# A change to a kernel

A Trainium2 kernel in Tile for eight cores. Each change is traced through the code before it is run; then its result is given, and at the end why.

## The inputs

From the reference program:

~~~python
kernel_name = 'mk_xattn_ffn_d1_seqx_r4_1e96a1'
~~~

The reference program's inputs, by name, type and shape, before any split over the cores:

~~~text
x: bfloat16 [4, 512, 256]
ctx_1024: bfloat16 [4, 512, 256]
L0_xattn_Wq: bfloat16 [256, 256]
L0_xattn_Wk: bfloat16 [256, 256]
L0_xattn_Wv: bfloat16 [256, 256]
L0_ffn_router_w: bfloat16 [256, 64]
L0_ffn_router_b: bfloat16 [64]
L0_ffn_w1: bfloat16 [64, 256, 64]
L0_ffn_b1: bfloat16 [64, 64]
L0_ffn_w2: bfloat16 [64, 64, 256]
L0_ffn_b2: bfloat16 [64, 256]
L0_ffn_sw1: bfloat16 [2, 256, 512]
L0_ffn_sb1: bfloat16 [2, 512]
L0_ffn_sw2: bfloat16 [2, 512, 256]
L0_ffn_sb2: bfloat16 [2, 256]
~~~

## The kernel

This version passes the check below.

~~~python
import numpy as np
import ml_dtypes
import concourse.bass as bass
import concourse.tile as tile
from concourse import mybir
from concourse.masks import make_identity
BF = mybir.dt.bfloat16
F32 = mybir.dt.float32
ALU = mybir.AluOpType
ACTF = mybir.ActivationFunctionType
ET = mybir.EngineType
GROUPS = [list(range(8))]
def input_shard_spec():
    return {
        "x": (("core_a", "core_b"), "hbm", None),
        "ctx_1024": (("core_a", "core_b"), None, None),
    }
def _tables():
    i = np.arange(128)
    vec = (2.0 * i + 0.4 * 256) / (1.4 * 256)
    freq = 1.0 / 10000.0 ** (i / 128.0)
    gamma = 0.96875
    def cs(pos, sign):
        amp = gamma ** (sign * pos)[:, None] * vec[None, :] ** (sign * pos / 512.0)[:, None]
        ang = pos[:, None] * freq[None, :]
        return amp * np.cos(ang), amp * np.sin(ang)
    pos = np.arange(256.0)
    cq, sq = cs(pos, 1.0)
    ck, sk = cs(pos, -1.0)
    ca, sa = cs(pos - 256.0, -1.0)
    base = np.concatenate([ck.T, sk.T, cq.T, sq.T], axis=1)
    nat = lambda a: a.reshape(2, 128, 128).transpose(1, 0, 2).reshape(128, 256)
    far = np.concatenate([nat(ca), nat(sa), nat(-sa)], axis=1)
    far = np.stack([np.zeros_like(far), far])
    bf = ml_dtypes.bfloat16
    return base.astype(bf), far.astype(bf)
def kernel(tc, ins, outs):
    nc = tc.nc
    out = outs[0]
    base_np, far_np = _tables()
    base_d = nc.inline_tensor(base_np, name="cbase")
    far_d = nc.inline_tensor(far_np, name="cfar")
    x, ctx = ins["x"], ins["ctx_1024"]
    V, S, G, PE = nc.vector, nc.scalar, nc.gpsimd, nc.tensor
    from contextlib import ExitStack
    with ExitStack() as es:
        sb = es.enter_context(tc.sbuf_pool(name="sb", bufs=1))
        pp = es.enter_context(tc.tile_pool(name="pp", bufs=8, space=bass.MemoryType.PSUM))
        def T(shape, dt, name):
            return sb.tile(shape, dt, name=name)
        def P(shape, dt, name):
            return pp.tile(shape, dt, name=name, tag="ps")
        ctxA = T([128, 2, 256], BF, "ctxA")
        ctxB = T([128, 2, 256], BF, "ctxB")
        wk = T([128, 2, 256], BF, "wk")
        wq = T([128, 2, 256], BF, "wq")
        wv = T([128, 2, 257], BF, "wv")
        xt = T([128, 2, 256], BF, "xt")
        tab = T([128, 4, 256], BF, "tab")
        far = T([128, 3, 256], BF, "far")
        rw = T([128, 2, 64], BF, "rw")
        rb = T([1, 64], BF, "rb")
        b1 = T([128, 2, 16], BF, "b1")
        sb1 = T([128, 8], BF, "sb1")
        b2 = T([128, 2, 256], BF, "b2")
        sb2 = T([2, 256], BF, "sb2")
        sw1 = T([128, 2, 2, 512], BF, "sw1")
        sw2 = T([128, 8, 256], BF, "sw2")
        w1 = [T([128, 2, 32, 64], BF, f"w1{g}") for g in range(2)]
        w2 = [T([128, 16, 256], BF, f"w2{g}") for g in range(2)]
        tokv = lambda a: a.rearrange("(t p) d -> p t d", p=128)
        sp = nc.sync
        with tc.manual_schedule(engines={ET.SP}):
            sp.dma_start(out=ctxA[:], in_=tokv(ctx[0, 0:256, :]))
            sp.dma_start(out=wk[:], in_=tokv(ins["L0_xattn_Wk"][:, :]))
            half = sp.snap(sp.partition_id() % 2)
            sp.dma_start(out=ctxB[:], in_=tokv(ctx[0, bass.ds(half * 256, 256), :]))
            sp.dma_start(out=far[:].rearrange("p a b -> p (a b)"),
                         in_=far_d[bass.ds(half, 1), :, :].rearrange("a p c -> (a p) c"))
            sp.dma_start(out=wv[:, :, 0:256], in_=tokv(ins["L0_xattn_Wv"][:, :]))
            for s in range(2):
                sp.dma_start(out=sw1[:, :, s], in_=ins["L0_ffn_sw1"][s].rearrange("(p k) h -> p k h", p=128))
            sp.dma_start(out=rw[:], in_=ins["L0_ffn_router_w"].rearrange("(p k) e -> p k e", p=128))
            sp.dma_start(out=rb[:], in_=ins["L0_ffn_router_b"].rearrange("(a e) -> a e", a=1))
            sp.dma_start(out=sb1[:], in_=ins["L0_ffn_sb1"].rearrange("s (p j) -> (s p) j", j=8))
            w1v = ins["L0_ffn_w1"].rearrange("e (p k) h -> p k e h", p=128)
            b1v = ins["L0_ffn_b1"].rearrange("e (s j) -> (e s) j", j=16)
            w2v = ins["L0_ffn_w2"].rearrange("e (s j) d -> (e s) j d", j=16)
            b2v = ins["L0_ffn_b2"]
            for c in range(2):
                sp.dma_start(out=w1[0][:, c], in_=w1v[:, c, 0:32])
            for g in range(2):
                sp.dma_start(out=b1[:, g], in_=b1v[g * 128:(g + 1) * 128])
            sp.dma_start(out=sw2[:], in_=ins["L0_ffn_sw2"].rearrange("s (p j) d -> (s p) j d", j=8))
            sp.dma_start(out=sb2[:], in_=ins["L0_ffn_sb2"][:, :])
            sp.dma_start(out=w2[0][:], in_=w2v[0:128])
            for g in range(2):
                sp.dma_start(out=b2[:, g], in_=b2v[g * 32:(g + 1) * 32, :].unsqueeze(1).to_broadcast([32, 4, 256]))
            for c in range(2):
                sp.dma_start(out=w1[1][:, c], in_=w1v[:, c, 32:64])
            sp.dma_start(out=w2[1][:], in_=w2v[128:256])
        ident = T([128, 128], BF, "ident")
        make_identity(nc, ident[:])
        tri = T([128, 128], BF, "tri")
        G.memset(tri[:], 1.0)
        G.affine_select(out=tri[:], in_=tri[:], compare_op=ALU.is_ge, fill=0.0, base=0, pattern=[[1, 128]],
                        channel_multiplier=-1)
        with tc.manual_schedule(engines={ET.PE, ET.Activation, ET.DVE}):
            S.dma_start(out=xt[:], in_=tokv(x[0]))
            S.dma_start(out=wq[:], in_=tokv(ins["L0_xattn_Wq"][:, :]))
            S.dma_start(out=tab[:].rearrange("p a n -> p (a n)"), in_=base_d[:, :])
            avg = T([128, 128], BF, "avg")
            V.memset(avg[:], 1.0 / 256)
            ones = T([2, 128], BF, "ones")
            V.memset(ones[:], 1.0)
            eps = T([128, 1], F32, "eps")
            V.memset(eps[:], 1e-5)
            scr = T([128, 1], F32, "scr")
            S.activation(scr[:], eps[:], ACTF.Sqrt)
            def transposed(src, name):
                ps = P([128, 2, 256], BF, "ps_" + name)
                for t in range(2):
                    for c in range(2):
                        PE.transpose(ps[:, c, t * 128:(t + 1) * 128], src(t, c), ident[:])
                return ps
            def flat(t):
                return lambda a, c: t[:, a, c * 128:(c + 1) * 128]
            psCA = transposed(flat(ctxA), "ca")
            psX = transposed(flat(xt), "x")
            ctxAT = T([128, 2, 256], BF, "ctxAT")
            xT = T([128, 2, 256], BF, "xT")
            ctxBT = T([128, 2, 256], BF, "ctxBT")
            V.tensor_copy(ctxAT[:], psCA[:])
            V.tensor_copy(xT[:], psX[:])
            psA = P([128, 2, 256], F32, "psA")
            for t in range(2):
                for c in range(2):
                    PE.matmul(psA[:, t], lhsT=ctxAT[:, c, t * 128:(t + 1) * 128], rhs=wk[:, c], start=(c == 0), stop=(c == 1))
            psCB = transposed(flat(ctxB), "cb")
            kAs = T([128, 2, 2, 128], BF, "kAs")
            S.copy(kAs[:].rearrange("p e t i -> p t i e"), psA[:].rearrange("p t (i e) -> p t i e", e=2))
            V.tensor_copy(ctxBT[:], psCB[:])
            psM = P([128, 256], F32, "psM")
            for c in range(2):
                PE.matmul(psM[:], lhsT=avg[:], rhs=wq[:, c], start=(c == 0), stop=(c == 1))
            wqc = T([128, 2, 256], BF, "wqc")
            V.tensor_tensor(wqc[:], wq[:], psM[:].unsqueeze(1).to_broadcast([128, 2, 256]), ALU.subtract)
            def project(w, srcT, name):
                ps = P([128, 2, 256], F32, "ps_" + name)
                for eo in range(2):
                    for c in range(2):
                        PE.matmul(ps[:, eo], lhsT=w[:, c, eo::2], rhs=srcT[:, c], start=(c == 0), stop=(c == 1))
                o = T([128, 2, 256], BF, name + "s")
                S.copy(o[:], ps[:])
                return o
            def rotate(o, tb, name):
                t1 = T([128, 2, 256], BF, name + "t1")
                t2 = T([128, 2, 256], BF, name + "t2")
                r = T([128, 2, 256], BF, name + "r")
                V.tensor_tensor(t1[:], o[:], tab[:, tb:tb + 1].to_broadcast([128, 2, 256]), ALU.mult)
                V.tensor_tensor(t2[:], o[:], tab[:, tb + 1:tb + 2].to_broadcast([128, 2, 256]), ALU.mult)
                V.tensor_tensor(r[:, 0], t1[:, 0], t2[:, 1], ALU.subtract)
                V.tensor_tensor(r[:, 1], t1[:, 1], t2[:, 0], ALU.add)
                return r
            kBs = project(wk, ctxBT, "kB")
            a1 = T([128, 2, 2, 128], BF, "a1")
            a2 = T([128, 2, 2, 128], BF, "a2")
            fl = lambda t: t[:].rearrange("p e t i -> p e (t i)")
            V.tensor_tensor(fl(a1), fl(kAs), far[:, 0:1].to_broadcast([128, 2, 256]), ALU.mult)
            V.tensor_tensor(fl(a2), fl(kAs), far[:, 1:3], ALU.mult)
            qs = project(wqc, xT, "q")
            psTT = [P([128, 256], F32, f"psTT{cb}") for cb in range(2)]
            for cb in range(2):
                cs = slice(cb * 128, (cb + 1) * 128)
                for t in range(2):
                    PE.matmul(psTT[cb][:].rearrange("p (e i) -> p e i", e=2), lhsT=ctxA[:, t, cs], rhs=a1[:, :, t], start=(t == 0), stop=False)
                for t in range(2):
                    PE.matmul(psTT[cb][:, 0:128], lhsT=ctxA[:, t, cs], rhs=a2[:, 1, t], start=False, stop=False)
                    PE.matmul(psTT[cb][:, 128:256], lhsT=ctxA[:, t, cs], rhs=a2[:, 0, t], start=False, stop=(t == 1))
            TT = T([128, 2, 256], BF, "TT")
            for cb in range(2):
                S.copy(TT[:, cb], psTT[cb][:])
            kBr = rotate(kBs, 0, "kB")
            wvm = T([128, 2], F32, "wvm")
            V.tensor_reduce(wvm[:], wv[:, :, 0:256], mybir.AxisListType.X, ALU.add)
            V.tensor_scalar(wv[:, :, 256], wvm[:], 1.0 / 256, None, ALU.mult)
            psV = [P([128, 257], F32, f"psV{t}") for t in range(2)]
            for t in range(2):
                for c in range(2):
                    PE.matmul(psV[t][:], lhsT=ctxBT[:, c, t * 128:(t + 1) * 128], rhs=wv[:, c], start=(c == 0), stop=(c == 1))
            Vs = T([128, 2, 257], BF, "Vs")
            qr = rotate(qs, 2, "q")
            psTV = [P([128, 257], F32, f"psTV{eo}") for eo in range(2)]
            TV = T([128, 2, 257], BF, "TV")
            for eo in range(2):
                for cb in range(2):
                    PE.matmul(psTV[eo][:], lhsT=TT[:, cb, eo * 128:(eo + 1) * 128], rhs=wv[:, cb], start=(cb == 0), stop=(cb == 1))
            for t in range(2):
                S.copy(Vs[:, t], psV[t][:])
            for eo in range(2):
                S.copy(TV[:, eo], psTV[eo][:])
            psS = [P([128, 256], F32, "psS0"), P([128, 128], F32, "psS1")]
            for kt in range(2):
                for eo in range(2):
                    PE.matmul(psS[kt][:], lhsT=kBr[:, eo, kt * 128:(kt + 1) * 128], rhs=qr[:, eo, kt * 128:],
                              start=(eo == 0), stop=(eo == 1))
            sc = [T([128, 256], BF, "sc0"), T([128, 128], BF, "sc1")]
            V.tensor_tensor(sc[0][:, 0:128], psS[0][:, 0:128], tri[:], ALU.mult)
            V.tensor_tensor(sc[1][:], psS[1][:], tri[:], ALU.mult)
            S.copy(sc[0][:, 128:], psS[0][:, 128:])
            st = T([128, 2, 6], F32, "st")
            mv = T([128, 2, 2], F32, "mv")
            sd = T([128, 2], F32, "sd")
            rs1 = T([128, 2], F32, "rs1")
            nrs1 = T([128, 2], F32, "nrs1")
            nmx = T([128, 2], F32, "nmx")
            for t in range(2):
                V.bn_stats(st[:, t], xt[:, t])
            for t in range(2):
                V.bn_aggr(mv[:, t], st[:, t])
            S.activation(sd[:], mv[:, :, 1], ACTF.Sqrt, bias=eps[:])
            V.reciprocal(rs1[:], sd[:])
            V.tensor_scalar(nrs1[:], rs1[:], -1.0, None, ALU.mult)
            V.tensor_scalar(nmx[:], mv[:, :, 0], -1.0, None, ALU.mult)
            x1 = [T([128, 256], F32, f"x1{t}") for t in range(2)]
            hn = [T([128, 256], BF, f"hn{t}") for t in range(2)]
            nm = [T([128, 1], F32, f"nm{t}") for t in range(2)]
            ss = [T([128, 1], F32, f"ss{t}") for t in range(2)]
            s2 = [T([128, 1], F32, f"s2{t}") for t in range(2)]
            r2 = [T([128, 1], F32, f"r2{t}") for t in range(2)]
            sq = T([128, 256], F32, "sq")
            psO = [P([128, 257], F32, f"psO{t}") for t in range(2)]
            for t in range(2):
                ts = slice(t * 128, (t + 1) * 128)
                PE.matmul(psO[t][:], lhsT=sc[0][:, ts], rhs=Vs[:, 0], start=True, stop=False)
                if t == 1:
                    PE.matmul(psO[t][:], lhsT=sc[1][:], rhs=Vs[:, 1], start=False, stop=False)
                for eo in range(2):
                    PE.matmul(psO[t][:], lhsT=qr[:, eo, ts], rhs=TV[:, eo], start=False, stop=(eo == 1))
            for t in range(2):
                V.tensor_scalar(nm[t][:], psO[t][:, 256:257], nrs1[:, t:t + 1], nmx[:, t:t + 1], ALU.mult, ALU.add)
                V.scalar_tensor_tensor(x1[t][:], psO[t][:, 0:256], rs1[:, t:t + 1], xt[:, t], ALU.mult, ALU.add)
                S.activation(sq[:], x1[t][:], ACTF.Square, bias=nm[t][:], accum_out=ss[t][:])
                S.activation(s2[t][:], ss[t][:], ACTF.Sqrt, scale=1.0 / 256, bias=eps[:])
            psH = P([128, 2, 256], BF, "psHT")
            for t in range(2):
                V.reciprocal(r2[t][:], s2[t][:])
                V.tensor_scalar(hn[t][:], x1[t][:], nm[t][:], r2[t][:], ALU.add, ALU.mult)
                for c in range(2):
                    PE.transpose(psH[:, c, t * 128:(t + 1) * 128], hn[t][:, c::2], ident[:])
            S.activation(scr[:], eps[:], ACTF.Silu)
            hT = T([128, 2, 256], BF, "hT")
            V.tensor_copy(hT[:], psH[:])
            psR = P([128, 2, 64], F32, "psR")
            for t in range(2):
                PE.matmul(psR[:, t], lhsT=ones[0:1, :], rhs=rb[:], start=True, stop=False)
                for c in range(2):
                    PE.matmul(psR[:, t], lhsT=hT[:, c, t * 128:(t + 1) * 128], rhs=rw[:, c], start=False, stop=(c == 1))
            m8 = T([128, 2, 8], F32, "m8")
            hm = T([128, 2], F32, "hm")
            th = T([128, 2, 64], F32, "th")
            den = T([128, 2, 64], F32, "den")
            ex = T([128, 2, 64], F32, "ex")
            em = T([128, 2, 64], F32, "em")
            ssum = T([128, 2], F32, "ssum")
            rsum = T([128, 2], F32, "rsum")
            b1f = T([128, 40], F32, "b1f")
            V.tensor_copy(b1f[:, 0:8], sb1[:])
            V.tensor_copy(b1f[:, 8:40], b1[:].rearrange("p g j -> p (g j)"))
            for t in range(2):
                V.max(m8[:, t], psR[:, t])
            V.tensor_scalar(hm[:], m8[:, :, 0], -0.5, None, ALU.mult)
            for t in range(2):
                S.activation(th[:, t], psR[:, t], ACTF.Tanh, bias=hm[:, t:t + 1], scale=0.5)
            V.tensor_scalar(den[:], th[:], -1.0, 1.0, ALU.mult, ALU.add)
            V.reciprocal(den[:], den[:])
            V.scalar_tensor_tensor(ex[:], th[:], 1.0, den[:], ALU.add, ALU.mult)
            for t in range(2):
                V.scalar_tensor_tensor(em[:, t], psR[:, t], m8[:, t, 7:8], ex[:, t], ALU.is_ge, ALU.mult,
                                       accum_out=ssum[:, t:t + 1])
            V.reciprocal(rsum[:], ssum[:])
            cwr = [T([128, 64, 4], BF, f"cwr{t}") for t in range(2)]
            for t in range(2):
                V.tensor_scalar(cwr[t][:], em[:, t].unsqueeze(2).to_broadcast([128, 64, 4]), rsum[:, t:t + 1], None, ALU.mult)
            gate = T([128, 2, 256], BF, "gate")
            acc = [P([128, 256], F32, f"acc{t}") for t in range(2)]
            act = [T([128, 2, 256], BF, f"act{p}") for p in range(20)]
            actg = [None] * 4 + [T([128, 2, 256], BF, f"actg{p}") for p in range(4, 20)]
            sw1f = sw1[:].rearrange("p k s (m j) -> p k (s m) j", j=8)
            w1f = [w[:].rearrange("p k e (s j) -> p k (e s) j", j=16) for w in w1]
            def up(pair):
                ps = P([128, 2, 256], F32, "psE")
                for i in range(2):
                    ch = 2 * pair + i
                    r = ch - 8
                    for c in range(2):
                        lhs = sw1f[:, c, :, ch] if ch < 8 else w1f[r // 16][:, c, :, r % 16]
                        PE.matmul(ps[:, i], lhsT=lhs, rhs=hT[:, c], start=(c == 0), stop=(c == 1))
                for i in range(2):
                    S.activation(act[pair][:, i], ps[:, i], ACTF.Silu, bias=b1f[:, 2 * pair + i:2 * pair + i + 1])
            def gating(pair):
                g = (2 * pair - 8) // 16
                V.tensor_tensor(actg[pair][:], act[pair][:], gate[:, g:g + 1].to_broadcast([128, 2, 256]), ALU.mult)
            first = [True, True]
            def down(t, pair):
                ts = slice(t * 128, (t + 1) * 128)
                for i in range(2):
                    ch = 2 * pair + i
                    r = ch - 8
                    a = act[pair] if ch < 8 else actg[pair]
                    w = sw2[:, ch] if ch < 8 else w2[r // 16][:, r % 16]
                    PE.matmul(acc[t][:], lhsT=a[:, i, ts], rhs=w, start=first[t], stop=False)
                    first[t] = False
            def gates():
                psG = P([128, 2, 256], BF, "psG")
                for g in range(2):
                    for t in range(2):
                        PE.transpose(psG[:, g, t * 128:(t + 1) * 128],
                                     cwr[t][:, 32 * g:32 * g + 32].rearrange("p a b -> p (a b)"), ident[:])
                V.tensor_copy(gate[:], psG[:])
                V.tensor_scalar(b2[:], b2[:], 0.25, None, ALU.mult)
            for p in range(4):
                up(p)
            up(4); down(0, 0); down(1, 0); up(5); down(0, 1); down(1, 1)
            gates()
            gating(4)
            up(6); down(0, 2); down(1, 2)
            gating(5)
            up(7); down(0, 3); down(1, 3)
            gating(6)
            nxt0, nxt1 = 4, 4
            for p in range(8, 20):
                up(p)
                gating(p - 1)
                down(0, nxt0); nxt0 += 1
                if p < 15:
                    down(1, nxt1); nxt1 += 1
            gating(19)
            fin = T([128, 2, 256], BF, "fin")
            every = [T([128, 8, 256], BF, f"every{t}") for t in range(2)]
            outv = out[:, :, :].flatten().rearrange("(r t p d) -> t p r d", r=8, t=2, p=128)
            def finish(t):
                PE.matmul(acc[t][:], lhsT=ones[:], rhs=sb2[:], start=False, stop=False)
                for g in range(2):
                    PE.matmul(acc[t][:], lhsT=gate[:, g, t * 128:(t + 1) * 128], rhs=b2[:, g], start=False, stop=(g == 1))
                V.tensor_tensor(fin[:, t], acc[t][:], x1[t][:], ALU.add)
            with tc.collective(replica_groups=GROUPS, shared_outs=[e[:] for e in every], sems=2) as cc:
                for t in range(2):
                    while t == 0 and nxt0 < 20:
                        down(0, nxt0); nxt0 += 1
                    while t == 1 and nxt1 < 20:
                        down(1, nxt1); nxt1 += 1
                    finish(t)
                    inc = cc.remote_dma_broadcast_einops(every[t][:], fin[:, t], remote_sem=cc.sems[t], repeat="R p f -> S p R f")
                for t in range(2):
                    cc.wait_inc(cc.sems[t], inc, acquire=[every[t][:]])
            for t in range(2):
                nc.sync.dma_start(out=outv[t], in_=every[t][:])
~~~

## The check

Each version is built for the chip and then run in the instruction-level simulator with its race detector on. The run must end, and the outputs must be finite and agree with the reference within bounds. A version can fail by a data race, a semaphore race, a deadlock, NaN or inf, wrong values, a read of memory that it has not written, or a refusal by the build. The simulator fills memory that was never written with NaN and refuses most reads of bytes that still belong to an earlier tile. Tile gives a tile its slot at its first write; tiles of one tag take their slots in the order in which the code first writes them, while other ready work may be reordered; a deadlock over slots is found when the kernel is built. The race detector takes semaphore waits and drains, with what follows from them, as order. Queue order serves between TensorE's matmuls and transposes, except in the row-tile case below; on another engine it does not order a compute instruction's write after an earlier compute instruction's read, whatever the distance. It also counts as data races, when nothing orders them, two engines on one PSUM bank and 32-partition quadrant, reads included; two matmuls from different row tiles of one tiling mode into one bank and quadrant; and two Pool instructions in which different Q7 cores both read or both write the same 16 partitions, the cores being counted from each operand's start partition. A wait on an engine's compute instruction covers its earlier compute instructions. Most reads of SBUF or PSUM bytes last written under another tensor's name are refused, padding included.

## Change 1, to the kernel above

~~~diff
--- before.py
+++ after.py
@@ -9,6 +9,9 @@
 ALU = mybir.AluOpType
 ACTF = mybir.ActivationFunctionType
 ET = mybir.EngineType
+WARM0 = [512] * 6
+WARM1 = [512] * 6
+WARM2 = [128]
 GROUPS = [list(range(8))]
 def input_shard_spec():
     return {
@@ -45,7 +48,8 @@
     from contextlib import ExitStack
     with ExitStack() as es:
         sb = es.enter_context(tc.sbuf_pool(name="sb", bufs=1))
-        pp = es.enter_context(tc.tile_pool(name="pp", bufs=8, space=bass.MemoryType.PSUM))
+        pp = es.enter_context(tc.tile_pool(name="pp", bufs=7, space=bass.MemoryType.PSUM))
+        pw = es.enter_context(tc.tile_pool(name="pw", bufs=1, space=bass.MemoryType.PSUM))
         def T(shape, dt, name):
             return sb.tile(shape, dt, name=name)
         def P(shape, dt, name):
@@ -54,9 +58,9 @@
         ctxB = T([128, 2, 256], BF, "ctxB")
         wk = T([128, 2, 256], BF, "wk")
         wq = T([128, 2, 256], BF, "wq")
-        wv = T([128, 2, 257], BF, "wv")
+        wv = T([128, 2, 256], BF, "wv")
         xt = T([128, 2, 256], BF, "xt")
-        tab = T([128, 4, 256], BF, "tab")
+        tab = T([128, 5, 256], BF, "tab")
         far = T([128, 3, 256], BF, "far")
         rw = T([128, 2, 64], BF, "rw")
         rb = T([1, 64], BF, "rb")
@@ -72,12 +76,11 @@
         sp = nc.sync
         with tc.manual_schedule(engines={ET.SP}):
             sp.dma_start(out=ctxA[:], in_=tokv(ctx[0, 0:256, :]))
-            sp.dma_start(out=wk[:], in_=tokv(ins["L0_xattn_Wk"][:, :]))
             half = sp.snap(sp.partition_id() % 2)
             sp.dma_start(out=ctxB[:], in_=tokv(ctx[0, bass.ds(half * 256, 256), :]))
             sp.dma_start(out=far[:].rearrange("p a b -> p (a b)"),
                          in_=far_d[bass.ds(half, 1), :, :].rearrange("a p c -> (a p) c"))
-            sp.dma_start(out=wv[:, :, 0:256], in_=tokv(ins["L0_xattn_Wv"][:, :]))
+            sp.dma_start(out=wv[:], in_=tokv(ins["L0_xattn_Wv"][:, :]))
             for s in range(2):
                 sp.dma_start(out=sw1[:, :, s], in_=ins["L0_ffn_sw1"][s].rearrange("(p k) h -> p k h", p=128))
             sp.dma_start(out=rw[:], in_=ins["L0_ffn_router_w"].rearrange("(p k) e -> p k e", p=128))
@@ -92,31 +95,41 @@
             for g in range(2):
                 sp.dma_start(out=b1[:, g], in_=b1v[g * 128:(g + 1) * 128])
             sp.dma_start(out=sw2[:], in_=ins["L0_ffn_sw2"].rearrange("s (p j) d -> (s p) j d", j=8))
+            sp.dma_start(out=w2[0][:], in_=w2v[0:128])
             sp.dma_start(out=sb2[:], in_=ins["L0_ffn_sb2"][:, :])
-            sp.dma_start(out=w2[0][:], in_=w2v[0:128])
             for g in range(2):
                 sp.dma_start(out=b2[:, g], in_=b2v[g * 32:(g + 1) * 32, :].unsqueeze(1).to_broadcast([32, 4, 256]))
             for c in range(2):
                 sp.dma_start(out=w1[1][:, c], in_=w1v[:, c, 32:64])
             sp.dma_start(out=w2[1][:], in_=w2v[128:256])
+        wz = T([128, 512], BF, "wz")
+        G.memset(wz[:], 0.0)
         ident = T([128, 128], BF, "ident")
         make_identity(nc, ident[:])
+        cen = T([128, 2, 128], BF, "cen")
+        G.memset(cen[:, 1], -1.0 / 256)
+        G.tensor_tensor(cen[:, 0], ident[:], cen[:, 1], ALU.add)
         tri = T([128, 128], BF, "tri")
         G.memset(tri[:], 1.0)
         G.affine_select(out=tri[:], in_=tri[:], compare_op=ALU.is_ge, fill=0.0, base=0, pattern=[[1, 128]],
                         channel_multiplier=-1)
+        G.tensor_scalar(tab[:, 4], tab[:, 3], -1.0, None, ALU.mult)
         with tc.manual_schedule(engines={ET.PE, ET.Activation, ET.DVE}):
             S.dma_start(out=xt[:], in_=tokv(x[0]))
+            S.dma_start(out=wk[:], in_=tokv(ins["L0_xattn_Wk"][:, :]))
             S.dma_start(out=wq[:], in_=tokv(ins["L0_xattn_Wq"][:, :]))
-            S.dma_start(out=tab[:].rearrange("p a n -> p (a n)"), in_=base_d[:, :])
-            avg = T([128, 128], BF, "avg")
-            V.memset(avg[:], 1.0 / 256)
+            S.dma_start(out=tab[:, 0:2].rearrange("p a n -> p (a n)"), in_=base_d[:, 0:512])
+            S.dma_start(out=tab[:, 2:4].rearrange("p a n -> p (a n)"), in_=base_d[:, 512:1024])
             ones = T([2, 128], BF, "ones")
             V.memset(ones[:], 1.0)
             eps = T([128, 1], F32, "eps")
             V.memset(eps[:], 1e-5)
             scr = T([128, 1], F32, "scr")
             S.activation(scr[:], eps[:], ACTF.Sqrt)
+            psW = pw.tile([128, 512], F32, name="psW")
+            def warm(*ns):
+                for n in ns:
+                    PE.matmul(psW[:, 0:n], lhsT=wz[:, 0:128], rhs=wz[:, 0:n], start=True, stop=True)
             def transposed(src, name):
                 ps = P([128, 2, 256], BF, "ps_" + name)
                 for t in range(2):
@@ -125,26 +138,36 @@
                 return ps
             def flat(t):
                 return lambda a, c: t[:, a, c * 128:(c + 1) * 128]
-            psCA = transposed(flat(ctxA), "ca")
-            psX = transposed(flat(xt), "x")
             ctxAT = T([128, 2, 256], BF, "ctxAT")
             xT = T([128, 2, 256], BF, "xT")
             ctxBT = T([128, 2, 256], BF, "ctxBT")
+            warm(*WARM0)
+            psCA = transposed(flat(ctxA), "ca")
             V.tensor_copy(ctxAT[:], psCA[:])
+            psX = transposed(flat(xt), "x")
             V.tensor_copy(xT[:], psX[:])
             psA = P([128, 2, 256], F32, "psA")
             for t in range(2):
                 for c in range(2):
                     PE.matmul(psA[:, t], lhsT=ctxAT[:, c, t * 128:(t + 1) * 128], rhs=wk[:, c], start=(c == 0), stop=(c == 1))
-            psCB = transposed(flat(ctxB), "cb")
             kAs = T([128, 2, 2, 128], BF, "kAs")
             S.copy(kAs[:].rearrange("p e t i -> p t i e"), psA[:].rearrange("p t (i e) -> p t i e", e=2))
+            st = T([128, 2, 6], F32, "st")
+            mv = T([128, 2, 2], F32, "mv")
+            sd = T([128, 2], F32, "sd")
+            rs1 = T([128, 2], F32, "rs1")
+            for t in range(2):
+                V.bn_stats(st[:, t], xt[:, t])
+            for t in range(2):
+                V.bn_aggr(mv[:, t], st[:, t])
+            psM = P([128, 2, 256], F32, "psM")
+            for co in range(2):
+                for ci in range(2):
+                    PE.matmul(psM[:, co], lhsT=cen[:, 0 if ci == co else 1], rhs=wq[:, ci], start=(ci == 0), stop=(ci == 1))
+            wqc = T([128, 2, 256], BF, "wqc")
+            S.copy(wqc[:], psM[:])
+            psCB = transposed(flat(ctxB), "cb")
             V.tensor_copy(ctxBT[:], psCB[:])
-            psM = P([128, 256], F32, "psM")
-            for c in range(2):
-                PE.matmul(psM[:], lhsT=avg[:], rhs=wq[:, c], start=(c == 0), stop=(c == 1))
-            wqc = T([128, 2, 256], BF, "wqc")
-            V.tensor_tensor(wqc[:], wq[:], psM[:].unsqueeze(1).to_broadcast([128, 2, 256]), ALU.subtract)
             def project(w, srcT, name):
                 ps = P([128, 2, 256], F32, "ps_" + name)
                 for eo in range(2):
@@ -153,15 +176,6 @@
                 o = T([128, 2, 256], BF, name + "s")
                 S.copy(o[:], ps[:])
                 return o
-            def rotate(o, tb, name):
-                t1 = T([128, 2, 256], BF, name + "t1")
-                t2 = T([128, 2, 256], BF, name + "t2")
-                r = T([128, 2, 256], BF, name + "r")
-                V.tensor_tensor(t1[:], o[:], tab[:, tb:tb + 1].to_broadcast([128, 2, 256]), ALU.mult)
-                V.tensor_tensor(t2[:], o[:], tab[:, tb + 1:tb + 2].to_broadcast([128, 2, 256]), ALU.mult)
-                V.tensor_tensor(r[:, 0], t1[:, 0], t2[:, 1], ALU.subtract)
-                V.tensor_tensor(r[:, 1], t1[:, 1], t2[:, 0], ALU.add)
-                return r
             kBs = project(wk, ctxBT, "kB")
             a1 = T([128, 2, 2, 128], BF, "a1")
             a2 = T([128, 2, 2, 128], BF, "a2")
@@ -169,88 +183,87 @@
             V.tensor_tensor(fl(a1), fl(kAs), far[:, 0:1].to_broadcast([128, 2, 256]), ALU.mult)
             V.tensor_tensor(fl(a2), fl(kAs), far[:, 1:3], ALU.mult)
             qs = project(wqc, xT, "q")
-            psTT = [P([128, 256], F32, f"psTT{cb}") for cb in range(2)]
+            psTT = P([128, 2, 256], F32, "psTT")
             for cb in range(2):
                 cs = slice(cb * 128, (cb + 1) * 128)
                 for t in range(2):
-                    PE.matmul(psTT[cb][:].rearrange("p (e i) -> p e i", e=2), lhsT=ctxA[:, t, cs], rhs=a1[:, :, t], start=(t == 0), stop=False)
-                for t in range(2):
-                    PE.matmul(psTT[cb][:, 0:128], lhsT=ctxA[:, t, cs], rhs=a2[:, 1, t], start=False, stop=False)
-                    PE.matmul(psTT[cb][:, 128:256], lhsT=ctxA[:, t, cs], rhs=a2[:, 0, t], start=False, stop=(t == 1))
+                    PE.matmul(psTT[:, cb].rearrange("p (e i) -> p e i", e=2), lhsT=ctxA[:, t, cs], rhs=a1[:, :, t], start=(t == 0), stop=False)
+                for t in range(2):
+                    PE.matmul(psTT[:, cb, 0:128], lhsT=ctxA[:, t, cs], rhs=a2[:, 1, t], start=False, stop=False)
+                    PE.matmul(psTT[:, cb, 128:256], lhsT=ctxA[:, t, cs], rhs=a2[:, 0, t], start=False, stop=(t == 1))
             TT = T([128, 2, 256], BF, "TT")
-            for cb in range(2):
-                S.copy(TT[:, cb], psTT[cb][:])
-            kBr = rotate(kBs, 0, "kB")
-            wvm = T([128, 2], F32, "wvm")
-            V.tensor_reduce(wvm[:], wv[:, :, 0:256], mybir.AxisListType.X, ALU.add)
-            V.tensor_scalar(wv[:, :, 256], wvm[:], 1.0 / 256, None, ALU.mult)
-            psV = [P([128, 257], F32, f"psV{t}") for t in range(2)]
+            S.copy(TT[:], psTT[:])
+            kBt1 = T([128, 2, 256], BF, "kBt1")
+            kBt2 = T([128, 2, 256], BF, "kBt2")
+            kBr = T([128, 2, 256], BF, "kBr")
+            V.tensor_tensor(kBt1[:], kBs[:], tab[:, 0:1].to_broadcast([128, 2, 256]), ALU.mult)
+            V.tensor_tensor(kBt2[:], kBs[:], tab[:, 1:2].to_broadcast([128, 2, 256]), ALU.mult)
+            V.tensor_tensor(kBr[:, 0], kBt1[:, 0], kBt2[:, 1], ALU.subtract)
+            V.tensor_tensor(kBr[:, 1], kBt1[:, 1], kBt2[:, 0], ALU.add)
+            q1 = T([128, 2, 256], BF, "q1")
+            q2 = T([128, 2, 256], BF, "q2")
+            V.tensor_tensor(q1[:], qs[:], tab[:, 2:3].to_broadcast([128, 2, 256]), ALU.mult)
+            V.tensor_tensor(q2[:], qs[:], tab[:, 3:5], ALU.mult)
+            psV = P([128, 2, 256], F32, "psV")
             for t in range(2):
                 for c in range(2):
-                    PE.matmul(psV[t][:], lhsT=ctxBT[:, c, t * 128:(t + 1) * 128], rhs=wv[:, c], start=(c == 0), stop=(c == 1))
-            Vs = T([128, 2, 257], BF, "Vs")
-            qr = rotate(qs, 2, "q")
-            psTV = [P([128, 257], F32, f"psTV{eo}") for eo in range(2)]
-            TV = T([128, 2, 257], BF, "TV")
+                    PE.matmul(psV[:, t], lhsT=ctxBT[:, c, t * 128:(t + 1) * 128], rhs=wv[:, c], start=(c == 0), stop=(c == 1))
+            Vs = T([128, 2, 256], BF, "Vs")
+            S.copy(Vs[:], psV[:])
+            psTV = P([128, 2, 256], F32, "psTV")
+            TV = T([128, 2, 256], BF, "TV")
             for eo in range(2):
                 for cb in range(2):
-                    PE.matmul(psTV[eo][:], lhsT=TT[:, cb, eo * 128:(eo + 1) * 128], rhs=wv[:, cb], start=(cb == 0), stop=(cb == 1))
-            for t in range(2):
-                S.copy(Vs[:, t], psV[t][:])
-            for eo in range(2):
-                S.copy(TV[:, eo], psTV[eo][:])
+                    PE.matmul(psTV[:, eo], lhsT=TT[:, cb, eo * 128:(eo + 1) * 128], rhs=wv[:, cb], start=(cb == 0), stop=(cb == 1))
+            S.copy(TV[:], psTV[:])
+            S.activation(sd[:], mv[:, :, 1], ACTF.Sqrt, bias=eps[:])
             psS = [P([128, 256], F32, "psS0"), P([128, 128], F32, "psS1")]
+            qterms = [(0, q1, 0), (1, q1, 1), (0, q2, 1), (1, q2, 0)]
             for kt in range(2):
-                for eo in range(2):
-                    PE.matmul(psS[kt][:], lhsT=kBr[:, eo, kt * 128:(kt + 1) * 128], rhs=qr[:, eo, kt * 128:],
-                              start=(eo == 0), stop=(eo == 1))
+                for n, (eo, qq, h) in enumerate(qterms):
+                    PE.matmul(psS[kt][:], lhsT=kBr[:, eo, kt * 128:(kt + 1) * 128], rhs=qq[:, h, kt * 128:],
+                              start=(n == 0), stop=(n == 3))
             sc = [T([128, 256], BF, "sc0"), T([128, 128], BF, "sc1")]
             V.tensor_tensor(sc[0][:, 0:128], psS[0][:, 0:128], tri[:], ALU.mult)
             V.tensor_tensor(sc[1][:], psS[1][:], tri[:], ALU.mult)
             S.copy(sc[0][:, 128:], psS[0][:, 128:])
-            st = T([128, 2, 6], F32, "st")
-            mv = T([128, 2, 2], F32, "mv")
-            sd = T([128, 2], F32, "sd")
-            rs1 = T([128, 2], F32, "rs1")
-            nrs1 = T([128, 2], F32, "nrs1")
-            nmx = T([128, 2], F32, "nmx")
-            for t in range(2):
-                V.bn_stats(st[:, t], xt[:, t])
-            for t in range(2):
-                V.bn_aggr(mv[:, t], st[:, t])
-            S.activation(sd[:], mv[:, :, 1], ACTF.Sqrt, bias=eps[:])
             V.reciprocal(rs1[:], sd[:])
-            V.tensor_scalar(nrs1[:], rs1[:], -1.0, None, ALU.mult)
-            V.tensor_scalar(nmx[:], mv[:, :, 0], -1.0, None, ALU.mult)
             x1 = [T([128, 256], F32, f"x1{t}") for t in range(2)]
             hn = [T([128, 256], BF, f"hn{t}") for t in range(2)]
+            sm = [T([128, 1], F32, f"sm{t}") for t in range(2)]
             nm = [T([128, 1], F32, f"nm{t}") for t in range(2)]
             ss = [T([128, 1], F32, f"ss{t}") for t in range(2)]
             s2 = [T([128, 1], F32, f"s2{t}") for t in range(2)]
             r2 = [T([128, 1], F32, f"r2{t}") for t in range(2)]
             sq = T([128, 256], F32, "sq")
-            psO = [P([128, 257], F32, f"psO{t}") for t in range(2)]
+            psO = [P([128, 256], F32, f"psO{t}") for t in range(2)]
             for t in range(2):
                 ts = slice(t * 128, (t + 1) * 128)
-                PE.matmul(psO[t][:], lhsT=sc[0][:, ts], rhs=Vs[:, 0], start=True, stop=False)
+                for n, (eo, qq, h) in enumerate(qterms):
+                    PE.matmul(psO[t][:], lhsT=qq[:, h, ts], rhs=TV[:, eo], start=(n == 0), stop=False)
+            for t in range(2):
+                ts = slice(t * 128, (t + 1) * 128)
+                PE.matmul(psO[t][:], lhsT=sc[0][:, ts], rhs=Vs[:, 0], start=False, stop=(t == 0))
                 if t == 1:
-                    PE.matmul(psO[t][:], lhsT=sc[1][:], rhs=Vs[:, 1], start=False, stop=False)
-                for eo in range(2):
-                    PE.matmul(psO[t][:], lhsT=qr[:, eo, ts], rhs=TV[:, eo], start=False, stop=(eo == 1))
-            for t in range(2):
-                V.tensor_scalar(nm[t][:], psO[t][:, 256:257], nrs1[:, t:t + 1], nmx[:, t:t + 1], ALU.mult, ALU.add)
-                V.scalar_tensor_tensor(x1[t][:], psO[t][:, 0:256], rs1[:, t:t + 1], xt[:, t], ALU.mult, ALU.add)
+                    PE.matmul(psO[t][:], lhsT=sc[1][:], rhs=Vs[:, 1], start=False, stop=True)
+            for t in range(2):
+                V.scalar_tensor_tensor(x1[t][:], psO[t][:], rs1[:, t:t + 1], xt[:, t], ALU.mult, ALU.add, accum_out=sm[t][:])
+                V.tensor_scalar(nm[t][:], sm[t][:], -1.0 / 256, None, ALU.mult)
                 S.activation(sq[:], x1[t][:], ACTF.Square, bias=nm[t][:], accum_out=ss[t][:])
                 S.activation(s2[t][:], ss[t][:], ACTF.Sqrt, scale=1.0 / 256, bias=eps[:])
-            psH = P([128, 2, 256], BF, "psHT")
+            warm(*WARM1)
+            hT = T([128, 2, 256], BF, "hT")
             for t in range(2):
                 V.reciprocal(r2[t][:], s2[t][:])
                 V.tensor_scalar(hn[t][:], x1[t][:], nm[t][:], r2[t][:], ALU.add, ALU.mult)
+            for t in range(2):
+                psH = P([128, 2, 128], BF, f"psH{t}")
                 for c in range(2):
-                    PE.transpose(psH[:, c, t * 128:(t + 1) * 128], hn[t][:, c::2], ident[:])
+                    PE.transpose(psH[:, c], hn[t][:, c::2], ident[:])
+                V.tensor_copy(hT[:, :, t * 128:(t + 1) * 128], psH[:])
+                if t == 0:
+                    warm(*WARM2)
             S.activation(scr[:], eps[:], ACTF.Silu)
-            hT = T([128, 2, 256], BF, "hT")
-            V.tensor_copy(hT[:], psH[:])
             psR = P([128, 2, 64], F32, "psR")
             for t in range(2):
                 PE.matmul(psR[:, t], lhsT=ones[0:1, :], rhs=rb[:], start=True, stop=False)
~~~

### Trace

1. The diff, hunk by hunk.
 - Constants `WARM0`, `WARM1`, `WARM2` list matmul widths.
 - The PSUM pool `pp` drops from 8 to 7 slots of tag "ps". A new pool `pw` takes one bank.
 - `wv` shrinks to 256 columns. `tab` grows from 4 to 5 rows of 256.
 - `wk` moves from the SP queue to the Activation queue. The `wv` DMA fills the whole tile. The `sb2` and `w2[0]` loads swap.
 - New Pool work: `wz`, `cen`, and `G.tensor_scalar(tab[:, 4], tab[:, 3], ...)`.
 - The single `tab` DMA becomes two, on rows 0:2 and 2:4. `avg` is removed and `psW` with `warm` is added.
 - The transposes are reordered, `bn_stats`/`bn_aggr` move up, and `psM` becomes [128, 2, 256], formed with `cen`.
 - `rotate` is removed. `psTT`, `psV` and `psTV` each become one tile.
 - Queries become `q1` and `q2`, with four `qterms`. The mean of x1 comes from an `accum_out`. `psH` becomes two tiles, with warm matmuls between them.

2. PSUM slots. `pp` has 7 banks and `pw` has 1, which is 8 banks of 2 KiB. The largest tiles, such as `psA` and `psM`, are 2 x 256 x 4 = 2048 bytes, one bank each. First writes run ca 1, x 2, A 3, M 4, CB 5, kB 6, q 7, then TT 8, V 9, TV 10, S0 11, S1 12, O0 13, O1 14, H0 15, H1 16, R 17. Does a first write wait on a reader that comes later? TT needs one slot freed: `psCA` was freed by the `ctxAT` copy, far earlier. V, TV, S0 and S1 follow the x, A, M and CB evacuations in the same way. O0 and O1 follow the copies to `kBs` and `qs`. In the last part two slots hold `acc0` and `acc1`, leaving five for `psE` and `psG`. Each `psE` is freed by its own two Silu reads, which wait on no later PE work. No cycle appears.

3. Warm matmuls. `wz` is [128, 512] BF, written by `G.memset(wz[:], 0.0)` before any warm call. `psW[:, 0:n]` with n = 512 fills one bank, which no other tile shares. Only TensorE writes it and nobody reads it. Queue order between TensorE writes suffices here, since K is 128 rows in every warm matmul and there are no separate row tiles. This closes.

4. `cen`. The two memsets and the add write all of `cen` in order: `cen[:, 1]`, then `cen[:, 0]` from `ident` and `cen[:, 1]`. Both inputs are SBUF, legal for Pool. For co = 0, ci = 0 the product is (I - 1/256) times wq chunk 0; ci = 1 adds -1/256 times chunk 1. That gives chunk 0 minus the column mean, equal to the old subtraction. The matrix is symmetric, so the lhsT transpose does not matter. The arithmetic holds.

5. Accumulation flags in shared banks. `psTT` holds cb 0 and cb 1 in one bank, and each opens with `start=(t == 0)`. The Trainium skill's PSUM page says that a first matmul clears the bits of the whole bank, not its data. Is the cb 0 group still open when cb 1 starts? Its last matmul, with `stop=(t == 1)`, precedes in the loop, so its data stays intact. `psM`, `psV` and `psTV` also complete one half before starting the other. `psO[0]` and `psO[1]` interleave, but they are different tiles in different banks. Values survive.

6. Rotation algebra. The old result was r0 = q0·c - q1·s and r1 = q1·c + q0·s. Now `q1` = (q0·c, q1·c), and `q2` multiplies `qs` by `tab[:, 3:5]`, giving (q0·s, q1·tab4). With tab4 = -s, `qterms` pairs kBr0 with q1[0] and q2[1], and kBr1 with q1[1] and q2[0]. This is right, provided that row 4 really holds -s.

7. Who writes row 3 before row 4 is formed? The line is `G.tensor_scalar(tab[:, 4], tab[:, 3], -1.0, None, ALU.mult)`. It stands after the `affine_select` on `tri` and before the `with tc.manual_schedule(engines={ET.PE, ET.Activation, ET.DVE})` block. The only writer of row 3 is `S.dma_start(out=tab[:, 2:4]...)`, inside that block, so later in the code. The SP block above holds no DMA to `tab`: its targets are ctxA, ctxB, far, wv, sw1, rw, rb, sb1, w1, b1, sw2, sb2, w2 and b2. At the point of the read, no earlier instruction has written any row of `tab`.

8. Could the scheduler place the DMA before the Pool read all the same? Dependencies come from the access history in traced order. The read comes first, so it has no write to depend on, and the later DMA into rows 2:4 gets a write-after-read edge on it. That edge makes the DMA wait for the Pool instruction. The wrong order is therefore enforced: the Pool instruction reads 256 bf16 columns of `tab[:, 3]` while they are unwritten on every schedule. `tab` has its own SBUF place in a pool of `bufs=1`, so these bytes hold the simulator's NaN fill. The first write of `tab` is this instruction's own row 4, which does not touch row 3.

9. What follows if the read went on: row 4 = NaN x -1 = NaN, never rewritten, since the DMAs cover only rows 0:2 and 2:4. `q2[:, 1]` would be NaN, then `psS`, `psO` and the outputs. The read itself is met first.

10. Remaining places. `sm` receives the sum of x1 over 256 columns from `accum_out`, and `nm` = -sum/256 is its negated mean. The old formula rebuilt the same mean from the extra column 256, so its removal with `wvm`, `nrs1` and `nmx` leaves no reader. `psH0` and `psH1` each get both chunk transposes before their copy to `hT`. `sd` is written by the moved Sqrt activation after `bn_aggr` and before `reciprocal`. `wk` is loaded by the Activation DMA, which precedes its `psA` readers in the code. SBUF growth is small: row 5 of `tab`, `wz` and `cen`, against the removal of `avg` and the rotation temporaries.

11. Weighing. The PSUM, flag and algebra suspicions close. The read of `tab[:, 3]` before its only writer is certain on every schedule, and the tracked edge forces that order instead of mending it. The forecast is a refused or reported read of never-written memory at the Pool `tensor_scalar`, early in the run. The nearest alternative is the same fault surfacing as NaN.

Verdict before the run: it reads memory that it has not written, or goes out of bounds (chance of passing: 4 in 100).

### Result

The version read memory that it had not written, or went out of bounds.

~~~text
concourse.bass_interp.WorkerFailure: Worker process crashed during simulation: 1 (exit code 1), 2 (exit code 1), 3 (exit code 1), 4 (exit code 1), 5 (exit code 1), 6 (exit code 1), 7 (exit code 1), 8 (exit code 1)
Worker 1 raised RuntimeError: Attempt to read data for sbuf tensor tab_109 (id: 12) accessed memory that's uninitialized
(The other workers' errors are in this exception's `raised`, and on stderr.)
~~~

## Trying a fix

Steps 7 and 8 found this fault: worker 1's uninitialized read of `tab_109` (id 12) is the Pool read of `tab[:, 3]`. A repair must put the negation after the DMA of rows 2:4 in the code, so that it gains a read-after-write wait.

~~~diff
--- before.py
+++ after.py
@@ -114,5 +114,4 @@
         G.affine_select(out=tri[:], in_=tri[:], compare_op=ALU.is_ge, fill=0.0, base=0, pattern=[[1, 128]],
                         channel_multiplier=-1)
-        G.tensor_scalar(tab[:, 4], tab[:, 3], -1.0, None, ALU.mult)
         with tc.manual_schedule(engines={ET.PE, ET.Activation, ET.DVE}):
             S.dma_start(out=xt[:], in_=tokv(x[0]))
@@ -121,4 +120,5 @@
             S.dma_start(out=tab[:, 0:2].rearrange("p a n -> p (a n)"), in_=base_d[:, 0:512])
             S.dma_start(out=tab[:, 2:4].rearrange("p a n -> p (a n)"), in_=base_d[:, 512:1024])
+            G.tensor_scalar(tab[:, 4], tab[:, 3], -1.0, None, ALU.mult)
             ones = T([2, 128], BF, "ones")
             V.memset(ones[:], 1.0)
~~~

The Pool read now follows its writer, and the later `q2` multiply waits for row 4. The block does not list Pool, but it already holds SP's output DMAs, which it does not list either, so the placement should build. No tile or bank is added. The remaining risk is a fault hidden so far: the seven-slot PSUM order, the `accum_out` sum, or rounding of the split query terms. Each looks sound in the code. Chance of passing: 90 in 100.

The patched version passed the check.

The pass confirms that the Pool read of `tab[:, 3]` now follows its DMA, and that no second fault was hidden in the simulator; the patched version was not run on a chip. The patch cures the fault: the one wait it adds is the data dependence itself. It gives up no part of the change. The other hunks passed only together, so none is proven alone.

## Why change 1 failed

The deciding rule is that Tile derives dependencies from the access history in the order in which the code traces them, so a read gets a wait only on writes traced before it. It comes from Tile's tracking of accesses. Before the change there was no row 4, and `rotate` read `tab` only after its single DMA in the code. A chip would be harmed: row 4 would be computed from whatever SBUF held. That was not run.

The trace in hindsight. The forecast was right. Steps 7 and 8 decided it. Step 2's count stands: with 7 slots taken in turn, TT as eighth follows ca, O0 as thirteenth follows kB and O1 as fourteenth follows q. Step 4 is false in "The two memsets and the add write all of `cen`": `cen` gets one memset, on `cen[:, 1]`, and one add; its conclusion holds all the same. Step 10 is false in "the removal of `avg` and the rotation temporaries": `kBt1`, `kBt2` and `kBr` stay, `q1` and `q2` replace the query's two temporaries, and only its result tile `qr` goes; its "row 5" is the fifth row, index 4. The patched version's pass settles the doubts of steps 2 to 6 and 10 for the simulator: slots, warm matmuls, `cen`, shared banks, the rotation terms and the `accum_out` mean.

To carry over. When a change adds an instruction that derives one part of a tile from another part, check that the write filling the source part stands earlier in the traced code, even if a different engine or scheduling block issues it.
